# A change to a kernel

A Trainium2 kernel in raw Bass. Each change is traced through the code before it is run; then its result is given, and at the end why.

## The inputs

From the reference program:

~~~python
kernel_name = 'mk_pixart_resid_d1_seqx_r4_71a25c'
~~~

The reference program's inputs, by name, type and shape:

~~~text
x: float32 [4, 512, 512]
ctx_2048: float32 [4, 512, 512]
itok_B_779_1933: int32 [4]
L0_ffn_gate_w: float32 [8, 512]
L0_ffn_w1: float32 [8, 512, 352]
L0_ffn_w2: float32 [8, 352, 512]
L0_ffn_w3: float32 [8, 512, 352]
L0_ffn_sw1: float32 [512, 352]
L0_ffn_sw2: float32 [352, 512]
L0_ffn_sw3: float32 [512, 352]
~~~

## The kernel

This version passes the check below. Parts that the changes do not touch are left out, as marked.

~~~python
from contextlib import ExitStack
import numpy as np
import concourse.bass as bass
from concourse import mybir
ALU = mybir.AluOpType
ACT = mybir.ActivationFunctionType
AX = mybir.AxisListType
F32 = mybir.dt.float32
F32R = mybir.dt.float32r
BF16 = mybir.dt.bfloat16
I32 = mybir.dt.int32
U32 = mybir.dt.uint32
P = 128
EPS = 1e-5
HEADS = 8
DH = 64
SCALE = 1.0 / (DH ** 0.5 * float(np.log(20)))
def part_sum(part):
    return 32 if part == 2 else 16
def load_part(sp, weights, part, w, landed):
    f = weights["f"][part]
    if part < 2:
        sp.dma_start(f[:, :, :], w.rearrange("(c p) h -> p c h", p=P)).then_inc(landed, 16)
        return
    m = f.shape[1] - 1
    rows = w.shape[0]
    sp.dma_start(f[:, 0:m, :], w[0:m * P].rearrange("(m p) n -> p m n", p=P)).then_inc(landed, 16)
    sp.dma_start(f[0:rows - m * P, m, :], w[m * P:rows]).then_inc(landed, 16)
def split_high(nc, weights, part, p, made):
    f, hi = weights["f"][part], weights["hi"][p][part]
    if part < 2:
        nc.scalar.activation(hi[:, :, :], f[:, :, :], ACT.Copy).then_inc(made, 1)
        return
    m, r = f.shape[1] - 1, weights["last_rows"]
    nc.scalar.activation(hi[:, 0:m, :], f[:, 0:m, :], ACT.Copy).then_inc(made, 1)
    nc.scalar.activation(hi[0:r, m, :], f[0:r, m, :], ACT.Copy).then_inc(made, 1)
def split_low(nc, weights, part, p, made):
    f, hi, lo = weights["f"][part], weights["hi"][p][part], weights["lo"][p][part]
    if part < 2:
        nc.vector.tensor_tensor(lo[:, :, :], f[:, :, :], hi[:, :, :].bitcast(F32), ALU.subtract).then_inc(made, 1)
        return
    m, r = f.shape[1] - 1, weights["last_rows"]
    nc.vector.tensor_tensor(lo[:, 0:m, :], f[:, 0:m, :], hi[:, 0:m, :].bitcast(F32), ALU.subtract).then_inc(made, 1)
    nc.vector.tensor_tensor(lo[0:r, m, :], f[0:r, m, :], hi[0:r, m, :].bitcast(F32), ALU.subtract).then_inc(made, 1)
def attention_block(nc, ctx, dims, dram, keep):
    B, C, L = dims["B"], dims["C"], dims["L"]
    NH = B * HEADS
    NT = B * C // P
    KC = L // P
    def sb(name, shape, dt=F32):
        return ctx.enter_context(nc.sbuf_tensor(name, shape, dt))
    def sem(name):
        return ctx.enter_context(nc.semaphore(name))
    x1, xt = keep["x1"], keep["xt"]
    ident, ones_f = keep["ident"], keep["ones_f"]
    gate_t, logits_t, weights = keep["gate_t"], keep["logits_t"], keep["weights"]
    E, H = dims["E"], dims["H"]
    xd = [sb(f"xd{p}", [P, L]) for p in range(2)]
    kd = [sb(f"kd{p}", [P, L]) for p in range(2)]
    k_rows = [sb(f"k_rows{p}", [P, 4, P]) for p in range(2)]
    q_f = sb("q_f", [DH, L])
    q_hi = [sb(f"q_hi{p}", [P, L], F32R) for p in range(2)]
    q_lo = [sb(f"q_lo{p}", [P, L], F32R) for p in range(2)]
    k_hl = [sb(f"k_hl{p}", [P, L], F32R) for p in range(2)]
    k_h1 = [sb(f"k_h1{p}", [P, L], F32R) for p in range(2)]
    v_t = [sb(f"v_t{p}", [P, KC, 3, DH]) for p in range(2)]
    probs = [sb(f"probs{p}", [P, KC, L]) for p in range(2)]
    diag = sb("diag", [P, KC, P], F32R)
    numer = sb("numer", [P, L])
    sums_t = sb("sums_t", [P, L])
    recip_col = sb("recip_col", [P, L // 32])
    recip = sb("recip", [P, L])
    attn = sb("attn", [P, L])
    x_hat = [sb(f"x_hat{p}", [P, L]) for p in range(2)]
    gate_sb = sb("gate_sb", [E, L])
    neg_ident = sb("neg_ident", [P, P])
    ones_r = sb("ones_r", [P, P], F32R)
    zeros_f = sb("zeros_f", [P, L])
    stats = [sb(f"stats{p}", [P, 6]) for p in range(2)]
    mv = [sb(f"mv{p}", [P, 2]) for p in range(2)]
    rstd = [sb(f"rstd{p}", [P, 2]) for p in range(2)]
    var_e = sb("var_e", [P, 1])
    minus_half = sb("minus_half", [P, 1])
    stats2 = sb("stats2", [P, 6])
    mv2 = sb("mv2", [P, 2])
    rstd2 = sb("rstd2", [P, 2])
    qmax = [sb(f"qmax{p}", [P, KC]) for p in range(2)]
    len_i = sb("len_i", [P, B], I32)
    len_f = sb("len_f", [P, B])
    len_ln = sb("len_ln", [P, B])
    s_pair = sb("s_pair", [P, NH // 2])
    ps_max = ctx.enter_context(nc.psum_tensor("ps_max", [P, 2, L], F32))
    ps_s = ctx.enter_context(nc.psum_tensor("ps_s", [P, KC, L], F32))
    ps_o = ctx.enter_context(nc.psum_tensor("ps_o", [P, L], F32))
    ps_t = ctx.enter_context(nc.psum_tensor("ps_t", [P, KC, P], F32))
    len_landed = sem("len_landed")
    x1_landed = sem("x1_landed")
    x_landed = [sem(f"x_landed{p}") for p in range(2)]
    k_landed = [sem(f"k_landed{p}") for p in range(2)]
    rows_landed = [sem(f"k_rows_landed{p}") for p in range(2)]
    pad_stored = sem("pad_stored")
    ident_zero = sem("ident_zero")
    ident_made = sem("ident_made")
    consts_made = sem("consts_made")
    len_cast = sem("len_cast")
    len_logged = sem("len_logged")
    scale_made = sem("scale_made")
    stats_raw = sem("stats_raw")
    stats_made = sem("stats_made")
    rstd_step = sem("rstd_step")
    rstd_made = sem("rstd_made")
    qhi_made = sem("qhi_made")
    khi_made = sem("khi_made")
    kh1_made = sem("kh1_made")
    qf_made = sem("qf_made")
    qlo_made = sem("qlo_made")
    klo_made = sem("klo_made")
    max_ready = sem("max_ready")
    max_taken = sem("max_taken")
    diag_made = sem("diag_made")
    row_ready = sem("row_ready")
    row_made = sem("row_made")
    v_made = sem("v_made")
    s_ready = sem("s_ready")
    exp_done = sem("exp_done")
    pv_done = sem("pv_done")
    numer_made = sem("numer_made")
    sums_turned = sem("sums_turned")
    recip_made = sem("recip_made")
    attn_made = sem("attn_made")
    x1_made = sem("x1_made")
    stats2_raw = sem("stats2_raw")
    stats2_made = sem("stats2_made")
    rstd2_made = sem("rstd2_made")
    xhat_made = sem("xhat_made")
    xhat_stored = sem("xhat_stored")
    xt_ready = sem("xt_ready")
    xt_made = sem("xt_made")
    gate_landed = sem("gate_landed")
    gate_turned = sem("gate_turned")
    gate_made = sem("gate_made")
    logits_ready = sem("logits_ready")
    logits_made = sem("logits_made")
    w_landed = [sem(f"shared_w{n}_landed") for n in (1, 3, 2)]
    whi_made = sem("shared_whi_made")
    wlo_made = sem("shared_wlo_made")
    pool_passed, act_passed, dve_passed, sp_passed = (sem(f"{e}_passed") for e in ("pool", "act", "dve", "sp"))
    x_rows = dram["x"].rearrange("b (h d) l -> (b h) d l", d=DH)
    c_rows = dram["ctx"].rearrange("b (h d) l -> (b h) d l", d=DH)
    xn_rows = dram["xn"]
    k_pairs = dram["ctx"].rearrange("b (i g j) (a f) -> (b i) a j g f", g=4, j=32, a=4)
    head_rows = [slice(0, DH), slice(DH, P)]
    def within(i, p, ahead=0):
        return not isinstance(i, int) or 0 <= 2 * i + p + ahead < NH
    block = ctx.enter_context(nc.Block("attention"))
    @block.sync
    def _(sp):
        def load(i, b):
            for p in range(2):
                if not isinstance(i, int) or i >= 1:
                    heads = 2 * i + (p - 1)
                    if not isinstance(i, int):
                        heads = sp.snap(heads)
                    sp.wait_ge(klo_made, heads)
                    sp.wait_ge(kh1_made, heads)
                    sp.wait_ge(qlo_made, heads)
                    sp.sem_inc(sp_passed, 1)
                for half in head_rows:
                    sp.dma_start(xd[p][half, :], x_rows[2 * i + p]).then_inc(x_landed[p], 16)
                for half in head_rows:
                    sp.dma_start(kd[p][half, :], c_rows[2 * i + p]).then_inc(k_landed[p], 16)
            if not isinstance(i, int) or i >= 2:
                pairs = i - 1 if isinstance(i, int) else sp.snap(i - 1)
                sp.wait_ge(v_made, pairs)
                sp.sem_inc(sp_passed, 1)
            for a in range(4):
                sp.dma_start(k_rows[b][a * 32:(a + 1) * 32, :, :], k_pairs[i, a]).then_inc(rows_landed[b], 16)
        def store(t, b):
            sp.wait_ge(xhat_made, t + 1)
            sp.dma_start(xn_rows[bass.ts(t, P), :], x_hat[b][:, :]).then_inc(xhat_stored, 16)
        load(0, 0)
        sp.dma_start(len_i[:, :], dram["lengths"].partition_broadcast(P)).then_inc(len_landed, 16)
        sp.dma_start(gate_sb[:, :], dram["gate"]).then_inc(gate_landed, 16)
        load(1, 1)
        sp.dma_start(x1[:, :, :], dram["x"].rearrange("b (t p) l -> p (b t) l", p=P)).then_inc(x1_landed, 16)
        sp.wait_ge(consts_made, 1)
        sp.dma_start(xn_rows[NT * P:NT * P + P, :], zeros_f[:, :]).then_inc(pad_stored, 16)
        sp.dma_start(dram["out"][NT * P:NT * P + P, :], zeros_f[:, :]).then_inc(pad_stored, 16)
        load(2, 0)
        load(3, 1)
        for n, w in enumerate((dram["sw1"], dram["sw3"], dram["sw2"])):
            load_part(sp, weights, n, w, w_landed[n])
        with sp.Fori(0, (NT - 4) // 2) as k:
            for b in range(2):
                load(k * 2 + (4 + b), b)
                store(k * 2 + b, b)
        for t in range(NT - 4, NT):
            store(t, t % 2)
        sp.wait_ge(xhat_stored, 16 * NT)
        sp.wait_ge(pad_stored, 32)
    @block.gpsimd
    def _(pool):
        nc.gpsimd.memset(ident[:, :], 0.0).then_inc(ident_zero, 1)
        pool.wait_ge(ident_zero, 1)
        nc.gpsimd.affine_select(out=ident[:, :], in_=ident[:, :], compare_op=ALU.not_equal, fill=1.0, base=0,
                                pattern=[[-1, P]], channel_multiplier=1).then_inc(ident_made, 1)
        nc.gpsimd.memset(minus_half[:, :], -0.5).then_inc(ident_zero, 1)
        pool.wait_ge(ident_zero, 2)
        def inverse_sigma(made, count, mean_var, out):
            nc.gpsimd.tensor_scalar(var_e[:, :], mean_var[:, 1:2], EPS, None, ALU.add).then_inc(rstd_step, 1)
            pool.wait_ge(rstd_step, count * 2 + 1)
            nc.gpsimd.tensor_tensor(out[:, 0:1], var_e[:, :], minus_half[:, :], ALU.pow).then_inc(rstd_step, 1)
            pool.wait_ge(rstd_step, count * 2 + 2)
            pool.sem_inc(pool_passed, 1)
            nc.gpsimd.tensor_scalar(out[:, 1:2], mean_var[:, 0:1], out[:, 0:1], -1.0, ALU.mult,
                                    ALU.mult).then_inc(made, 1)
        def queries(i, p, calls):
            pool.wait_ge(stats_made, 2 * i + p + 1)
            pool.sem_inc(pool_passed, 1)
            inverse_sigma(rstd_made, calls, mv[p], rstd[p])
            pool.wait_ge(rstd_made, 2 * i + p + 1)
            pool.sem_inc(pool_passed, 1)
            nc.gpsimd.tensor_scalar(q_f[:, :], xd[p][0:DH, :], rstd[p][0:DH, 0:1], rstd[p][0:DH, 1:2], ALU.mult,
                                    ALU.add).then_inc(qf_made, 1)
            pool.wait_ge(qhi_made, 2 * i + p + 1)
            pool.wait_ge(qf_made, 2 * i + p + 1)
            nc.gpsimd.tensor_tensor(q_lo[p][0:DH, :], q_f[:, :], q_hi[p][0:DH, :].bitcast(F32),
                                    ALU.subtract).then_inc(qlo_made, 1)
            pool.wait_ge(qlo_made, 2 * i + p + 1)
            pool.sem_inc(pool_passed, 1)
        def add_attention(i):
            pool.wait_ge(attn_made, i + 1)
            nc.gpsimd.tensor_tensor(x1[:, i, :], x1[:, i, :], attn[:, :], ALU.add).then_inc(x1_made, 1)
            pool.wait_ge(x1_made, i + 1)
            pool.sem_inc(pool_passed, 1)
        def tile_sigma(t, calls):
            pool.wait_ge(stats2_made, t + 1)
            pool.sem_inc(pool_passed, 1)
            inverse_sigma(rstd2_made, calls, mv2, rstd2)
        for n in range(3):
            queries(n // 2, n % 2, n)
        pool.wait_ge(x1_landed, 16)
        def pair(i, calls):
            later = within(i, 0, 3)
            if later:
                queries(i + 1, 1, calls)
            if not isinstance(i, int) or i >= 1:
                add_attention(i - 1)
            if within(i, 0, 4):
                queries(i + 2, 0, calls + 1)
            if not isinstance(i, int) or i >= 1:
                tile_sigma(i - 1, calls + 2 if within(i, 0, 4) else calls + 1 if later else calls)
        pair(0, 3)
        with pool.Fori(1, NT - 2) as i:
            pair(i, i * 3 + 2)
        calls = (NT - 2) * 3 + 2
        pair(NT - 2, calls)
        pair(NT - 1, calls + 2)
        add_attention(NT - 1)
        tile_sigma(NT - 1, calls + 3)
    @block.scalar
    def _(act):
        def highs(i, p):
            act.wait_ge(k_landed[p], 32 * (i + 1))
            if not isinstance(i, int) or i >= 1:
                act.wait_ge(s_ready, 2 * (2 * i + p - 1))
            nc.scalar.activation(k_hl[p][:, :], kd[p][:, :], ACT.Copy).then_inc(khi_made, 1)
            act.wait_ge(rstd_made, 2 * i + p + 1)
            act.wait_ge(x_landed[p], 32 * (i + 1))
            nc.scalar.activation(q_hi[p][:, :], xd[p][:, :], ACT.Identity, scale=rstd[p][:, 0:1],
                                 bias=rstd[p][:, 1:2]).then_inc(qhi_made, 1)
            nc.scalar.activation(k_h1[p][0:DH, :], kd[p][0:DH, :], ACT.Copy).then_inc(kh1_made, 1)
        def max_row(i, p):
            act.wait_ge(row_ready, 2 * i + p + 1)
            nc.scalar.activation(q_lo[p][DH:DH + 1, :], ps_max[DH:DH + 1, 0, :], ACT.Copy).then_inc(row_made, 1)
        def exponents(i, p):
            if not isinstance(i, int) or i >= 1:
                act.wait_ge(pv_done, 2 * i + p - 1)
            for half in range(2):
                c = slice(half * KC // 2, (half + 1) * KC // 2)
                act.wait_ge(s_ready, 2 * (2 * i + p) + half + 1)
                act.sem_inc(act_passed, 1)
                nc.scalar.activation(probs[p][:, c, :], ps_s[:, c, :], ACT.Exp,
                                     scale=s_pair[:, bass.ts(i, 1)]).then_inc(exp_done, 1)
        def numerators(i, p):
            act.wait_ge(pv_done, 2 * i + p + 1)
            if not isinstance(i, int) or i >= 1:
                act.wait_ge(attn_made, i)
            rows = head_rows[p]
            nc.scalar.activation(numer[rows, :], ps_o[rows, :], ACT.Copy).then_inc(numer_made, 1)
        def tile_high(t):
            act.wait_ge(xt_ready, t + 1)
            nc.scalar.activation(xt[:, :, bass.ts(t, P)], ps_t[:, :, :], ACT.Copy).then_inc(xt_made, 1)
        def step(i, p, b):
            if within(i, p, -1):
                numerators(*((i - 1, 1) if p == 0 else (i, 0)))
            if within(i, p, 1):
                exponents(*((i, 1) if p == 0 else (i + 1, 0)))
            if p and (not isinstance(i, int) or i >= 2):
                tile_high(i - 2)
            if within(i, p, 3):
                highs(*((i + 1, 1) if p == 0 else (i + 2, 0)))
            if within(i, p, 2):
                max_row(i + 1, p)
        def weights_high(part):
            act.wait_ge(w_landed[part], part_sum(part))
            split_high(nc, weights, part, 0, whi_made)
        act.wait_ge(consts_made, 1)
        highs(0, 0)
        act.wait_ge(len_cast, 1)
        nc.scalar.activation(len_ln[:, :], len_f[:, :], ACT.Ln).then_inc(len_logged, 1)
        highs(0, 1)
        act.wait_ge(gate_turned, 1)
        nc.scalar.activation(gate_t[:, :, :], ps_t[:, :, 0:E], ACT.Copy).then_inc(gate_made, 1)
        max_row(0, 0)
        act.wait_ge(scale_made, 1)
        exponents(0, 0)
        highs(1, 0)
        max_row(0, 1)
        for i in range(4):
            step(i, 0, i % 2)
            step(i, 1, i % 2)
        with act.Fori(0, (NT - 6) // 2) as k:
            for b in range(2):
                step(k * 2 + (4 + b), 0, b)
                step(k * 2 + (4 + b), 1, b)
        step(NT - 2, 0, 0)
        step(NT - 2, 1, 0)
        weights_high(0)
        step(NT - 1, 0, 1)
        weights_high(1)
        step(NT - 1, 1, 1)
        weights_high(2)
        numerators(NT - 1, 1)
        tile_high(NT - 2)
        for q in range(dims["early_logits"]):
            act.wait_ge(logits_ready, q + 1)
            nc.scalar.activation(logits_t[:, bass.ts(q, L)], ps_max[0:E, q % 2, :], ACT.Copy).then_inc(logits_made, 1)
        tile_high(NT - 1)
    @block.vector
    def _(dve):
        nc.vector.memset(zeros_f[:, :], 0.0).then_inc(consts_made, 1)
        nc.vector.memset(ones_f[:, :], 1.0)
        for b in range(2):
            last = nc.vector.memset(v_t[b][:, :, 1, :], 1.0)
        last.then_inc(consts_made, 1)
        dve.wait_ge(consts_made, 2)
        nc.vector.tensor_copy(ones_r[:, :], ones_f[:, :])
        for p in range(2):
            nc.vector.tensor_copy(q_lo[p][DH:96, :], zeros_f[DH:96, :])
            nc.vector.tensor_copy(k_h1[p][DH:96, :], zeros_f[DH:96, :]).then_inc(consts_made, 1)
        dve.wait_ge(consts_made, 4)
        for p in range(2):
            nc.vector.tensor_scalar(k_h1[p][DH:DH + 1, :], zeros_f[DH:DH + 1, :], 1.0, None,
                                    ALU.add).then_inc(consts_made, 1)
        dve.wait_ge(ident_made, 1)
        nc.vector.tensor_scalar(neg_ident[:, :], ident[:, :], -1.0, None, ALU.mult).then_inc(consts_made, 1)
        def head_stats(i, p):
            dve.wait_ge(x_landed[p], 32 * (i + 1))
            nc.vector.bn_stats(stats[p][:, :], xd[p][:, :]).then_inc(stats_raw, 1)
            if not isinstance(i, int) or i >= 1:
                dve.wait_ge(rstd_made, 2 * i + p - 1)
            dve.wait_ge(stats_raw, 2 * i + p + 1)
            dve.sem_inc(dve_passed, 1)
            nc.vector.bn_aggr(mv[p][:, :], stats[p][:, :]).then_inc(stats_made, 1)
        def key_low(i, p):
            dve.wait_ge(khi_made, 2 * i + p + 1)
            nc.vector.tensor_tensor(k_hl[p][DH:P, :], kd[p][DH:P, :], k_hl[p][DH:P, :].bitcast(F32),
                                    ALU.subtract).then_inc(klo_made, 1)
        def values(i, b, turns):
            dve.wait_ge(rows_landed[b], 64 * (turns + 1))
            if not isinstance(i, int) or i >= 2:
                dve.wait_ge(pv_done, 2 * i - 2)
            for p in range(2):
                last = nc.vector.transpose(v_t[b][:, :, 2 * p, :].rearrange("p c (g j) -> p g c j", g=2),
                                           k_rows[b][:, 2 * p:2 * p + 2, :].rearrange("p g (j c) -> p g c j", c=KC))
            last.then_inc(v_made, 1)
        def take_max(i, p, half):
            dve.wait_ge(max_ready, 2 * (2 * i + p) + half + 1)
            nc.vector.tensor_reduce(qmax[p][:, 2 * half:2 * half + 2], ps_max[:, :, :], AX.X,
                                    ALU.max).then_inc(max_taken, 1)
        def spread_max(i, p):
            dve.wait_ge(max_taken, 2 * (2 * i + p) + 2)
            if not isinstance(i, int) or i >= 1 or p:
                dve.wait_ge(row_ready, 2 * i + p)
            nc.vector.tensor_tensor(diag[:, :, :], neg_ident[:, :].unsqueeze(1).to_broadcast([P, KC, P]),
                                    qmax[p][:, :].unsqueeze(2).to_broadcast([P, KC, P]),
                                    ALU.mult).then_inc(diag_made, 1)
        def turn_sums(i, p):
            dve.wait_ge(pv_done, 2 * i + p + 1)
            if not isinstance(i, int) or i >= 1:
                dve.wait_ge(recip_made, 2 * i - 1)
            nc.vector.transpose(sums_t[head_rows[p], :], ps_o[head_rows[1 - p], :]).then_inc(sums_turned, 1)
        def normalize(i):
            dve.wait_ge(sums_turned, 2 * i + 2)
            nc.vector.reciprocal(recip_col[:, :],
                                 sums_t[:, :].rearrange("p (b c) -> p b c", c=32)[:, :, 0]).then_inc(recip_made, 1)
            dve.wait_ge(recip_made, 2 * i + 1)
            nc.vector.transpose(recip[:, :],
                                recip_col[:, :].unsqueeze(2).to_broadcast([P, L // 32, 32])).then_inc(recip_made, 1)
            dve.wait_ge(recip_made, 2 * i + 2)
            dve.wait_ge(numer_made, 2 * i + 2)
            if not isinstance(i, int) or i >= 1:
                dve.wait_ge(x1_made, i)
            nc.vector.tensor_tensor(attn[:, :], numer[:, :], recip[:, :], ALU.mult).then_inc(attn_made, 1)
        def tile_stats(t):
            dve.wait_ge(x1_made, t + 1)
            nc.vector.bn_stats(stats2[:, :], x1[:, t, :]).then_inc(stats2_raw, 1)
            dve.wait_ge(stats2_raw, t + 1)
            dve.sem_inc(dve_passed, 1)
            nc.vector.bn_aggr(mv2[:, :], stats2[:, :]).then_inc(stats2_made, 1)
        def tile_norm(t, b):
            dve.wait_ge(rstd2_made, t + 1)
            if not isinstance(t, int) or t >= 1:
                dve.wait_ge(xhat_stored, 16 * t)
            if not isinstance(t, int) or t >= 2:
                dve.wait_ge(xt_ready, t - 1)
            nc.vector.tensor_scalar(x_hat[b][:, :], x1[:, t, :], rstd2[:, 0:1], rstd2[:, 1:2], ALU.mult,
                                    ALU.add).then_inc(xhat_made, 1)
        head_stats(0, 0)
        key_low(0, 0)
        head_stats(0, 1)
        dve.wait_ge(len_landed, 16)
        nc.vector.tensor_copy(len_f[:, :], len_i[:, :]).then_inc(len_cast, 1)
        take_max(0, 0, 0)
        key_low(0, 1)
        take_max(0, 0, 1)
        spread_max(0, 0)
        dve.wait_ge(len_logged, 1)
        nc.vector.tensor_scalar(s_pair[:, :].rearrange("p (b h) -> p b h", b=B),
                                len_ln[:, :].unsqueeze(2).to_broadcast([P, B, HEADS // 2]), SCALE, None,
                                ALU.mult).then_inc(scale_made, 1)
        values(0, 0, 0)
        take_max(0, 1, 0)
        take_max(0, 1, 1)
        spread_max(0, 1)
        head_stats(1, 0)
        key_low(1, 0)
        def step(i, p, b, turns):
            if within(i, p, -1):
                turn_sums(*((i - 1, 1) if p == 0 else (i, 0)))
            if within(i, p, 2):
                take_max(i + 1, p, 0)
            if within(i, p, 3):
                head_stats(*((i + 1, 1) if p == 0 else (i + 2, 0)))
            if within(i, p, 2):
                take_max(i + 1, p, 1)
                spread_max(i + 1, p)
            if within(i, p, 3):
                key_low(*((i + 1, 1) if p == 0 else (i + 2, 0)))
            if p == 0 and within(i, p, -1):
                normalize(i - 1)
                if within(i, p, -4):
                    tile_norm(i - 2, b)
            if p == 0 and within(i, p, 2):
                values(i + 1, 1 - b, turns + b)
            if p and within(i, p, -2):
                tile_stats(i - 1)
        for i in range(4):
            step(i, 0, i % 2, i // 2)
            step(i, 1, i % 2, i // 2)
        with dve.Fori(0, (NT - 6) // 2) as k:
            for b in range(2):
                step(k * 2 + (4 + b), 0, b, k + 2)
                step(k * 2 + (4 + b), 1, b, k + 2)
        def weights_low(part):
            dve.wait_ge(whi_made, part + 1)
            split_low(nc, weights, part, 0, wlo_made)
        step(NT - 2, 0, 0, NT // 2 - 1)
        step(NT - 2, 1, 0, NT // 2 - 1)
        step(NT - 1, 0, 1, NT // 2 - 1)
        weights_low(0)
        step(NT - 1, 1, 1, NT // 2 - 1)
        tile_norm(NT - 2, 0)
        weights_low(1)
        turn_sums(NT - 1, 1)
        normalize(NT - 1)
        dve.wait_ge(whi_made, 4)
        weights_low(2)
        tile_stats(NT - 1)
        tile_norm(NT - 1, 1)
    @block.tensor
    def _(pe):
        def max_scores(i, p, half):
            pe.wait_ge(klo_made, 2 * i + p + 1)
            pe.wait_ge(qhi_made, 2 * i + p + 1)
            if half or p or not isinstance(i, int) or i >= 1:
                pe.wait_ge(max_taken, 2 * (2 * i + p) + half)
            if half == 0 and (p or not isinstance(i, int) or i >= 1):
                pe.wait_ge(row_made, 2 * i + p)
            for j in range(2):
                last = nc.tensor.matmul(ps_max[:, j, :], q_hi[p][:, bass.ts(2 * half + j, P)], k_hl[p][:, :],
                                        start=True, stop=True)
            last.then_inc(max_ready, 1)
        def spread_row(i, p):
            pe.wait_ge(diag_made, 2 * i + p + 1)
            nc.tensor.matmul(ps_max[:, 0, :], ones_r[:, :], diag[:, :, :], start=True,
                             stop=True).then_inc(row_ready, 1)
        def chunk_keys(k, c, rows):
            return k[0:rows, c:L:KC]
        def scores(i, p):
            if p or not isinstance(i, int) or i >= 1:
                pe.wait_ge(exp_done, 2 * (2 * i + p))
            for c in range(KC):
                nc.tensor.matmul(ps_s[:, c, :], chunk_keys(k_hl[p], c, P), q_hi[p][:, :], start=True, stop=False)
            pe.wait_ge(row_made, 2 * i + p + 1)
            pe.wait_ge(kh1_made, 2 * i + p + 1)
            pe.wait_ge(qlo_made, 2 * i + p + 1)
            for c in range(KC):
                last = nc.tensor.matmul(ps_s[:, c, :], chunk_keys(k_h1[p], c, 96), q_lo[p][0:96, :],
                                        start=False, stop=True)
                if c % 2:
                    last.then_inc(s_ready, 1)
        def weigh_values(i, p, b, chunks):
            for c in chunks:
                if c == 0:
                    pe.wait_ge(v_made, i + 1)
                    if p or not isinstance(i, int) or i >= 1:
                        pe.wait_ge(numer_made, 2 * i + p)
                        pe.wait_ge(sums_turned, 2 * i + p)
                if c % 2 == 0:
                    pe.wait_ge(exp_done, 2 * (2 * i + p) + c // 2 + 1)
                last = nc.tensor.matmul(ps_o[:, :], v_t[b][:, c, p:p + 2, :], probs[p][:, c, :], start=c == 0,
                                        stop=c == KC - 1)
            if KC - 1 in chunks:
                last.then_inc(pv_done, 1)
        def turn_tile(t, b):
            pe.wait_ge(xhat_made, t + 1)
            if not isinstance(t, int) or t >= 1:
                pe.wait_ge(xt_made, t)
            for c in range(KC):
                last = nc.tensor.transpose(ps_t[:, c, :], x_hat[b][:, bass.ts(c, P)], ident[:, :])
            last.then_inc(xt_ready, 1)
        def step(i, p, b, turns):
            if within(i, p, 1):
                scores(*((i, 1) if p == 0 else (i + 1, 0)))
            if within(i, p, 2):
                max_scores(i + 1, p, 0)
            if p and within(i, p, -4):
                turn_tile(i - 2, b)
            weigh_values(i, p, b, [0])
            if within(i, p, 2):
                max_scores(i + 1, p, 1)
            weigh_values(i, p, b, [1, 2, 3])
            if within(i, p, 2):
                spread_row(i + 1, p)
        pe.wait_ge(ident_made, 1)
        pe.wait_ge(consts_made, 7)
        max_scores(0, 0, 0)
        pe.wait_ge(gate_landed, 16)
        for c in range(KC):
            last = nc.tensor.transpose(ps_t[:, c, 0:E], gate_sb[:, bass.ts(c, P)], ident[0:E, 0:E])
        last.then_inc(gate_turned, 1)
        max_scores(0, 0, 1)
        spread_row(0, 0)
        scores(0, 0)
        max_scores(0, 1, 0)
        max_scores(0, 1, 1)
        spread_row(0, 1)
        for i in range(4):
            step(i, 0, i % 2, i // 2)
            step(i, 1, i % 2, i // 2)
        with pe.Fori(0, (NT - 6) // 2) as k:
            for b in range(2):
                step(k * 2 + (4 + b), 0, b, k + 2)
                step(k * 2 + (4 + b), 1, b, k + 2)
        for i in range(NT - 2, NT):
            step(i, 0, i % 2, i // 2)
            step(i, 1, i % 2, i // 2)
        turn_tile(NT - 2, 0)
        pe.wait_ge(row_made, NH)
        for q in range(dims["early_logits"]):
            pe.wait_ge(xt_made, (q + 1) * (L // P))
            for c in range(KC):
                last = nc.tensor.matmul(ps_max[0:E, q % 2, :], gate_t[:, c, :], xt[:, c, bass.ts(q, L)], start=c == 0,
                                        stop=c == KC - 1)
            last.then_inc(logits_ready, 1)
        turn_tile(NT - 1, 1)
def experts_block(nc, ctx, dims, dram, keep):
    T, L, E, H = dims["T"], dims["L"], dims["E"], dims["H"]
    NT = T // P
    GROUP = 2 * P
    NS = T // GROUP
    NX = 2 * T // GROUP + E - 1
    KC = L // P
    MH = -(-H // P)
    HR = [min(P, H - m * P) for m in range(MH)]
    assert NS == 8 and NX % 2 == 1 and KC == 4 and MH == 3 and E == 8
    def sb(name, shape, dt=F32):
        return ctx.enter_context(nc.sbuf_tensor(name, shape, dt))
    def ps(name, shape, dt=F32):
        return ctx.enter_context(nc.psum_tensor(name, shape, dt))
    def sem(name):
        return ctx.enter_context(nc.semaphore(name))
# ... lines 595 to 622 left out
    before = sb("before", [P, E])
# ... lines 624 to 647 left out
    S = {n: sem(n) for n in names}
# ... lines 649 to 652 left out
    LAST = NS + NX - 1
    def at_least(v, bound):
        return not isinstance(v, int) or v >= bound
    def at_most(v, bound):
        return not isinstance(v, int) or v <= bound
    def run(eng, step, between=None):
        for G in range(2):
            step(G, G)
            if between is not None and G == 0:
                between()
        with eng.Fori(1, (NS - 2) // 2) as k:
# ... lines 664 to 673 left out
    def _(sp):
        def load(k, w, parts):
            for part in parts:
                if k is not None and at_least(k, 2):
                    if part < 2:
                        sp.wait_ge(S["upper_lo_made"], 2 * k - 3 + part)
                    else:
                        sp.wait_ge(S["lower_lo_made"], 2 * k - 2)
                load_part(sp, weights, part, w[part], w_landed[part])
        def load_group(s, parts):
            e = sp.value_load(group_e[0:1, bass.ds(s, 1)], min_val=0, max_val=E - 1)
            load(s + 1, [dram["w1"][e], dram["w3"][e], dram["w2"][e]], parts)
        def store(t):
            sp.wait_ge(S["y_taken"], t + 1)
            sp.dma_start(out[bass.ts(t, P), :], x1[:, t, :]).then_inc(S["out_stored"], 16)
# ... lines 689 to 704 left out
        load_group(NX - 1, (2,))
    @block.gpsimd
    def _(pool):
        nc.gpsimd.memset(upper[:, :], 1.0).then_inc(S["upper_zero"], 1)
        pool.wait_ge(S["upper_zero"], 1)
        nc.gpsimd.affine_select(out=upper[:, :], in_=upper[:, :], compare_op=ALU.is_gt, fill=0.0, base=0,
                                pattern=[[1, P]], channel_multiplier=-1).then_inc(S["upper_made"], 1)
        nc.gpsimd.iota(iota_e[:, :], [[1, E]], base=0, channel_multiplier=0,
                       allow_small_or_imprecise_dtypes=True).then_inc(S["iota_made"], 1)
        nc.gpsimd.iota(iota_g[:, :], [[1, NX + 1]], base=0, channel_multiplier=0,
                       allow_small_or_imprecise_dtypes=True).then_inc(S["iota_made"], 1)
        nc.gpsimd.iota(entry[:, :, :, 0], [[P, NT], [0, 2]], base=0, channel_multiplier=1).then_inc(S["entry_iota"], 1)
        nc.gpsimd.iota(table[:, :, 0], [[0, 2 * NX]], base=T, channel_multiplier=1).then_inc(S["entry_iota"], 1)
        nc.gpsimd.iota(table[:, :, 1], [[0, 2 * NX]], base=0, channel_multiplier=0).then_inc(S["entry_iota"], 1)
        pool.wait_ge(S["entry_iota"], 3)
        table_dram = slot_table.rearrange("(g p) w -> p g w", p=P)
# ... lines 721 to 724 left out
        for i in range(NT):
            for j in range(2):
                nc.gpsimd.indirect_dma_start(
                    slot_table, bass.IndirectOffsetOnAxis(ap=dest[:, j, i:i + 1], axis=0), entry[:, i, j, :],
                    None).then_inc(S["table_filled"], 16)
# ... lines 730 to 732 left out
        def slots_for(s, slots, made):
            if not isinstance(s, int):
                pool.sem_inc(S["gather_passed"], 1)
            nc.gpsimd.tensor_copy(slots[:, :, :], table[:, bass.ts(s, 2), :]).then_inc(made, 1)
        def fetch(s, p):
            if at_least(s, 2):
                pool.wait_ge(S["turned"], 2 * (s - 1))
            slots_for(s, slots_in[p], S["ins_made"])
            pool.wait_ge(S["ins_made"], s + 1)
            pool.sem_inc(S["gather_passed"], 1)
            for j in range(2):
                nc.gpsimd.indirect_dma_start(
                    x_rows[:, 2 * p + j, :], None, xn,
                    bass.IndirectOffsetOnAxis(ap=slots_in[p][:, j, 0:1], axis=0)).then_inc(x_landed[p], 16)
        def add(s, p):
            for j in range(2):
                pool.wait_ge(S["y_taken"], 2 * (NS + s) + j + 1)
                if j or at_least(s, 1):
                    pool.wait_ge(S["add_done"], 16 * (2 * s + j))
                pool.sem_inc(S["gather_passed"], 1)
                nc.gpsimd.indirect_dma_start(
                    out, bass.IndirectOffsetOnAxis(ap=slots_out[p][:, j, 0:1], axis=0), y_sb[j][:, :], None,
                    compute_op=ALU.add).then_inc(S["add_done"], 16)
        def step(s, p):
            add(s, p)
            if at_most(s, NX - 4):
                fetch(s + 3, 1 - p)
            if at_most(s, NX - 3):
                pool.wait_ge(S["add_done"], 32 * (s + 1))
                slots_for(s + 2, slots_out[p], S["outs_made"])
# ... lines 763 to 776 left out
    def _(act):
        def split_x(G, b, j, s=None):
            if at_least(G, 2):
                act.wait_ge(S["hu_ready"], 3 * (G - 1))
            if s is None:
                source = xt[:, :, bass.ds(G * GROUP + j * P, P)]
            else:
                act.wait_ge(S["turned"], 2 * s + j + 1)
                source = ps_x[j][:, :, :]
            nc.scalar.activation(x_hi[b][:, :, bass.ts(j, P)], source, ACT.Copy).then_inc(S["xhi_made"], 1)
        def gate(G, m):
            act.wait_ge(S["hu_ready"], 3 * G + m + 1)
            if at_least(G, 1):
                act.wait_ge(S["gf_made"], 3 * G + m - 2)
            nc.scalar.activation(silu[0:HR[m], m, :], ps_h[m][0:HR[m], 0, :], ACT.Silu).then_inc(S["silu_made"], 1)
        def weight_y(G, s, p):
            for j in range(2):
                act.wait_ge(S["y_ready"], 2 * G + j + 1)
                act.wait_ge(S["outs_made"], s + 1)
                if at_least(s, 1):
                    act.wait_ge(S["add_done"], 16 * (2 * s - 1 + j))
                nc.scalar.activation(y_sb[j][:, :], ps_y[j][:, :], ACT.Copy,
                                     scale=slots_out[p][:, j, 1:2].bitcast(F32)).then_inc(S["y_taken"], 1)
        def upper_high(k, p, part):
            act.wait_ge(S["hu_ready"], 3 * (k + (NS - 2)))
            act.wait_ge(w_landed[part], 16 * k)
            split_high(nc, weights, part, p, S["upper_hi_made"])
        def lower_high(k, p):
            act.wait_ge(S["y_ready"], 2 * (k + (NS - 2)))
            act.wait_ge(w_landed[2], 32 * k)
            split_high(nc, weights, 2, p, S["lower_hi_made"])
# ... lines 808 to 818 left out
        def step(G, b, s=None, h=None):
            routed_2 = s is not None and at_least(s, -2) and at_most(s, NX - 3)
            if routed_2:
                upper_high(s + 3, 1 - b, 0)
                upper_high(s + 3, 1 - b, 1)
            if at_most(G, LAST - 1):
                gate(G + 1, 0)
            if s is not None and at_least(s, 0):
                weight_y(G, s, b)
            if s is None:
                for j in range(2):
                    split_x(G + 2, b, j)
            elif routed_2:
                for j in range(2):
                    split_x(G + 2, b, j, s + 2)
            if s is not None and at_least(s, -1) and at_most(s, NX - 2):
                lower_high(s + 2, b)
            if at_most(G, LAST - 1):
                gate(G + 1, 1)
                gate(G + 1, 2)
        run(act, step)
    @block.vector
    def _(dve):
        def split_x(G, b, j, s=None):
            dve.wait_ge(S["xhi_made"], 2 * G + j + 1)
            source = xt[:, :, bass.ds(G * GROUP + j * P, P)] if s is None else ps_x[j][:, :, :]
            nc.vector.tensor_tensor(x_lo[b][:, :, bass.ts(j, P)], source, x_hi[b][:, :, bass.ts(j, P)].bitcast(F32),
                                    ALU.subtract).then_inc(S["xlo_made"], 1)
        def hidden(G, m):
            r = HR[m]
            dve.wait_ge(S["silu_made"], 3 * G + m + 1)
            nc.vector.tensor_tensor(g_f[0:r, m, :], silu[0:r, m, :], ps_h[m][0:r, 1, :],
                                    ALU.mult).then_inc(S["gf_made"], 1)
            dve.wait_ge(S["gf_made"], 3 * G + m + 1)
            if at_least(G, 1):
                dve.wait_ge(S["y_ready"], 2 * G)
            nc.vector.tensor_copy(g_hi[0:r, m, :], g_f[0:r, m, :]).then_inc(S["ghi_made"], 1)
            dve.wait_ge(S["ghi_made"], 3 * G + m + 1)
            nc.vector.tensor_tensor(g_lo[0:r, m, :], g_f[0:r, m, :], g_hi[0:r, m, :].bitcast(F32),
                                    ALU.subtract).then_inc(S["glo_made"], 1)
        def add_x1(G):
            for j in range(2):
                dve.wait_ge(S["y_ready"], 2 * G + j + 1)
                t = G * 2 + j
                nc.vector.tensor_tensor(x1[:, t, :], ps_y[j][:, :], x1[:, t, :], ALU.add).then_inc(S["y_taken"], 1)
        def upper_low(k, p, part):
            dve.wait_ge(S["upper_hi_made"], 2 * k - 1 + part)
            split_low(nc, weights, part, p, S["upper_lo_made"])
        def lower_low(k, p):
            dve.wait_ge(S["lower_hi_made"], 2 * k)
            split_low(nc, weights, 2, p, S["lower_lo_made"])
# ... lines 870 to 904 left out
        def places():
# ... lines 906 to 908 left out
            def routed(ins):
                steps[0] += 1
                ins.then_inc(S["route_step"], 1)
                dve.wait_ge(S["route_step"], steps[0])
# ... lines 913 to 916 left out
            routed(nc.vector.tensor_copy(before[:, 1:E], running[:, 0:E - 1, NT - 1]))
            routed(nc.vector.tensor_tensor(count[:, :], running[:, :, NT - 1], before[:, :], ALU.subtract))
            routed(nc.vector.tensor_scalar(need[:, :], count[:, :], 1.0 / GROUP, 0.5 - 0.5 / GROUP, ALU.mult, ALU.add))
            routed(nc.vector.tensor_scalar(need_up[:, :], need[:, :], 8388608.0, None, ALU.add))
# ... lines 921 to 925 left out
            nc.vector.tensor_scalar(group_e[:, :], group_f[:, :], float(E - 1), None, ALU.min).then_inc(S["group_made"], 1)
            routed(nc.vector.tensor_tensor(starts[:, :], ends[:, :], need[:, :], ALU.subtract))
            routed(nc.vector.scalar_tensor_tensor(starts[:, :], starts[:, :], float(GROUP), before[:, :], ALU.mult,
                                                  ALU.subtract))
            routed(nc.vector.tensor_tensor(place_a[:, :, :].rearrange("p e i -> p (e i)"),
                                           running[:, :, :].rearrange("p e i -> p (e i)"), totals, ALU.subtract))
            routed(nc.vector.tensor_tensor(place_a[:, :, :], place_a[:, :, :], ranks, ALU.add))
            routed(nc.vector.tensor_tensor(place_a[:, :, :], place_a[:, :, :],
# ... lines 934 to 939 left out
        def step(G, b, s=None, h=None):
            routed_2 = s is not None and at_least(s, -2) and at_most(s, NX - 3)
            if routed_2:
                upper_low(s + 3, 1 - b, 0)
                upper_low(s + 3, 1 - b, 1)
            if s is None or not at_least(s, 0):
                add_x1(G)
            if at_most(G, LAST - 1):
                hidden(G + 1, 0)
            if s is None:
                for j in range(2):
                    split_x(G + 2, b, j)
            elif routed_2:
                for j in range(2):
                    split_x(G + 2, b, j, s + 2)
            if s is not None and at_least(s, -1) and at_most(s, NX - 2):
                lower_low(s + 2, b)
            if at_most(G, LAST - 1):
                hidden(G + 1, 1)
                hidden(G + 1, 2)
# ... lines 960 to 968 left out
    def _(pe):
# ... lines 970 to 1000 left out
        def turn(s, h, p):
            pe.wait_ge(x_landed[p], 32 * (h + 1))
            for j in range(2):
                if at_least(s, 1):
                    pe.wait_ge(S["xlo_made"], 2 * (s + NS) + j - 1)
                for c in range(KC):
                    last = nc.tensor.transpose(ps_x[j][:, c, :], x_rows[:, 2 * p + j, bass.ts(c, P)], ident[:, :])
                last.then_inc(S["turned"], 1)
# ... lines 1009 to 1019 left out
        def count_ranks():
            pe.wait_ge(S["either_made"], 1)
            pe.wait_ge(S["upper_made"], 1)
            pe.wait_ge(S["consts_set"], 1)
            by_expert = either[:, :, :].rearrange("p i e -> p e i")
            nc.tensor.matmul(ps_r[:, 1, :], upper[:, :], by_expert, start=True, stop=True)
            nc.tensor.matmul(ps_r[:, 2, :], ones_b[:, :], by_expert, start=True, stop=True).then_inc(S["ranks_ready"], 1)
        def step(G, b, s=None, h=None):
            routed, routed_1 = s is not None and at_least(s, 0), s is not None and at_least(s, -1)
            set_1 = (s + 2, b) if routed_1 else (None, 0)
            if at_most(G, LAST - 1):
                up(G + 1, 1 - b, [0], *set_1)
            if isinstance(G, int) and G == 0:
                count_ranks()
            down(G, *((s + 1, 1 - b) if routed else (None, 0)))
            if s is not None and at_least(s, -2) and at_most(s, NX - 3):
                turn(s + 2, h + 1, b)
            if at_most(G, LAST - 1):
                up(G + 1, 1 - b, [1, 2], *set_1)
        run(pe, step)
def build(nc, ins, out):
    x = ins["x"]
    B, C, L = x.shape
    E, _, H = ins["L0_ffn_w1"].shape
    T = B * C
    NT = T // P
    NX = 2 * T // (2 * P) + E - 1
    dims = {"B": B, "C": C, "L": L, "T": T, "E": E, "H": H, "routed_scale": 2.5, "early_logits": 2}
    dram = {
# ... lines 1049 to 1051 left out
        "xn": nc.dram_tensor("xn", (T + P, L), F32, kind="Internal").ap(),
        "slots": nc.dram_tensor("slots", (NX * 2 * P, 2), U32, kind="Internal").ap(),
    }
    with ExitStack() as common:
        def sb(name, shape, dt=F32):
            return common.enter_context(nc.sbuf_tensor(name, shape, dt))
# ... lines 1058 to 1062 left out
        KC, MH = L // P, -(-H // P)
# ... lines 1064 to 1070 left out
_INS = ['x', 'ctx_2048', 'itok_B_779_1933', 'L0_ffn_gate_w', 'L0_ffn_w1', 'L0_ffn_w2', 'L0_ffn_w3', 'L0_ffn_sw1',
        'L0_ffn_sw2', 'L0_ffn_sw3']
def kernel(**inputs):
# ... lines 1074 to 1077 left out
    for name in _INS:
        a = np.ascontiguousarray(inputs[name])
        arrays[f"in_{name}_dram"] = a
        aps[name] = nc.dram_tensor(f"in_{name}_dram", a.shape, mybir.dt.from_np(a.dtype), kind="ExternalInput").ap()
    shape = inputs["x"].shape
    rows = shape[0] * shape[1]
    out = nc.dram_tensor("out_0_dram", (rows + P, shape[2]), F32, kind="ExternalOutput").ap()
# ... lines 1085 to 1088 left out
~~~

## The check

Each version is built for the chip and then run in the instruction-level simulator with its race detector on. The run must end, and the outputs must be finite and agree with the reference within bounds. A version can fail by a data race, a semaphore race, a deadlock, NaN or inf, wrong values, a read of memory that it has not written, or a refusal by the build. The simulator fills memory that was never written with NaN and refuses most reads of bytes that still belong to an earlier tile.

## Change 1, to the kernel above

~~~diff
--- before.py
+++ after.py
@@ -162,8 +162,8 @@
                     if not isinstance(i, int):
                         heads = sp.snap(heads)
                     sp.wait_ge(klo_made, heads)
+                    sp.wait_ge(qlo_made, heads)
                     sp.wait_ge(kh1_made, heads)
-                    sp.wait_ge(qlo_made, heads)
                     sp.sem_inc(sp_passed, 1)
                 for half in head_rows:
                     sp.dma_start(xd[p][half, :], x_rows[2 * i + p]).then_inc(x_landed[p], 16)
@@ -218,6 +218,9 @@
             pool.wait_ge(stats_made, 2 * i + p + 1)
             pool.sem_inc(pool_passed, 1)
             inverse_sigma(rstd_made, calls, mv[p], rstd[p])
+            pool.wait_ge(khi_made, 2 * i + p + 1)
+            nc.gpsimd.tensor_tensor(k_hl[p][DH:P, :], kd[p][DH:P, :], k_hl[p][DH:P, :].bitcast(F32),
+                                    ALU.subtract).then_inc(klo_made, 1)
             pool.wait_ge(rstd_made, 2 * i + p + 1)
             pool.sem_inc(pool_passed, 1)
             nc.gpsimd.tensor_scalar(q_f[:, :], xd[p][0:DH, :], rstd[p][0:DH, 0:1], rstd[p][0:DH, 1:2], ALU.mult,
@@ -226,6 +229,7 @@
             pool.wait_ge(qf_made, 2 * i + p + 1)
             nc.gpsimd.tensor_tensor(q_lo[p][0:DH, :], q_f[:, :], q_hi[p][0:DH, :].bitcast(F32),
                                     ALU.subtract).then_inc(qlo_made, 1)
+            pool.wait_ge(klo_made, 2 * i + p + 1)
             pool.wait_ge(qlo_made, 2 * i + p + 1)
             pool.sem_inc(pool_passed, 1)
         def add_attention(i):
@@ -363,10 +367,6 @@
             dve.wait_ge(stats_raw, 2 * i + p + 1)
             dve.sem_inc(dve_passed, 1)
             nc.vector.bn_aggr(mv[p][:, :], stats[p][:, :]).then_inc(stats_made, 1)
-        def key_low(i, p):
-            dve.wait_ge(khi_made, 2 * i + p + 1)
-            nc.vector.tensor_tensor(k_hl[p][DH:P, :], kd[p][DH:P, :], k_hl[p][DH:P, :].bitcast(F32),
-                                    ALU.subtract).then_inc(klo_made, 1)
         def values(i, b, turns):
             dve.wait_ge(rows_landed[b], 64 * (turns + 1))
             if not isinstance(i, int) or i >= 2:
@@ -418,12 +418,10 @@
             nc.vector.tensor_scalar(x_hat[b][:, :], x1[:, t, :], rstd2[:, 0:1], rstd2[:, 1:2], ALU.mult,
                                     ALU.add).then_inc(xhat_made, 1)
         head_stats(0, 0)
-        key_low(0, 0)
         head_stats(0, 1)
         dve.wait_ge(len_landed, 16)
         nc.vector.tensor_copy(len_f[:, :], len_i[:, :]).then_inc(len_cast, 1)
         take_max(0, 0, 0)
-        key_low(0, 1)
         take_max(0, 0, 1)
         spread_max(0, 0)
         dve.wait_ge(len_logged, 1)
@@ -435,7 +433,6 @@
         take_max(0, 1, 1)
         spread_max(0, 1)
         head_stats(1, 0)
-        key_low(1, 0)
         def step(i, p, b, turns):
             if within(i, p, -1):
                 turn_sums(*((i - 1, 1) if p == 0 else (i, 0)))
@@ -446,13 +443,11 @@
             if within(i, p, 2):
                 take_max(i + 1, p, 1)
                 spread_max(i + 1, p)
-            if within(i, p, 3):
-                key_low(*((i + 1, 1) if p == 0 else (i + 2, 0)))
             if p == 0 and within(i, p, -1):
                 normalize(i - 1)
                 if within(i, p, -4):
                     tile_norm(i - 2, b)
-            if p == 0 and within(i, p, 2):
+            if p and within(i, p, 1):
                 values(i + 1, 1 - b, turns + b)
             if p and within(i, p, -2):
                 tile_stats(i - 1)
~~~

### Trace

1. The diff, hunk by hunk.
- Hunk 1 (sync, `load`): swaps the waits on `qlo_made` and `kh1_made`, same `heads`.
- Hunk 2 (gpsimd, `queries`): adds a wait on `khi_made` and the subtract into `k_hl[p][DH:P, :]`, incrementing `klo_made`.
- Hunk 3 (gpsimd): adds a wait on `klo_made` at the end of `queries`.
- Hunks 4 to 6 (vector): remove `key_low`, its `khi_made` wait and its three prologue calls.
- Hunk 7 (vector, `step`): removes the looped `key_low`; moves `values(i + 1, ...)` from p == 0 to p == 1 (`v_t`, `k_rows`, `rows_landed`, `pv_done`, `v_made`).

2. Sizes. `NS == 8` and `GROUP = 256` give T = 2048 and NT = 16; KC = 4 gives L = 512. The head index is h = 2i + p, 32 heads.

3. Hunk 1. Both waits still precede the DMAs on the same queue with the same counts. Nothing changes in what they guard.

4. Is the new gpsimd instruction legal? `k_hl` and `kd` are `sbuf_tensor`s, so no PSUM is touched. All three operands start at partition 64. The neighbouring gpsimd subtract writes `q_lo`, also F32R, with an F32 bitcast input, so the dtype form is already accepted on this engine. The partition start 64 is the new element: the Trainium skill, page "GPSIMD Engine Reference", gives core k partitions 16k to 16k+15, so cores 4 to 7 serve these on their own lanes.

5. Are its reads ordered? `highs(h)` writes all of `k_hl[p]` with `.then_inc(khi_made, 1)` after `act.wait_ge(k_landed[p], 32 * (i + 1))`. `pool.wait_ge(khi_made, 2 * i + p + 1)` therefore covers both the copy and the `kd` landing. The earlier PE readers of `k_hl[p]` (head h-2) are closed by `act.wait_ge(s_ready, 2 * (2 * i + p - 1))` ahead of that copy.

6. Does `klo_made` count as before? `queries` runs for heads 0, 1, 2, then `pair(i)` runs 2i+3 and 2i+4; `pair(14)` runs 31 only, `pair(15)` none. That is one increment per head in order, 32 in all. `max_scores` waits h+1 and `load` waits h-1 before overwriting `kd[p]`. Hunk 3 holds the next increment until this one has landed. The neighbours, `inverse_sigma` and the `q_f` instruction, share no bytes with the subtract.

7. Does the `khi_made` wait on gpsimd close a cycle? In `highs(h)` the `k_hl` copy comes before `act.wait_ge(rstd_made, h+1)`, and `inverse_sigma` is issued before the new wait. `queries(h)` already waits on `qhi_made` h+1, which ACT raises later in the same `highs(h)`. The new wait is met earlier than one that exists, so it adds no edge.

8. What goes with `key_low` on DVE? Only `dve.wait_ge(khi_made, ...)`. The following DVE work has its own waits: `take_max` on `max_ready`, `head_stats` on `x_landed`, `rstd_made` and `stats_raw`, `normalize` on `sums_turned`. `xd[p]` reload against `bn_stats`: `qlo_made` follows `stats_made` on gpsimd, unchanged. `klo_made` now also follows `stats_made` h+1. In the prologue `head_stats(0,0)` and `head_stats(0,1)` precede `take_max(0,0,0)`, so heads 0 and 1 have their statistics in time.

9. Hunk 7, counts. At p = 1, `within(i, 1, 1)` is 2i+2 < 32, so i = 0..14 and `values(1..15)` run, as before. `b` and `turns` are the same for both p: i = 0 gives `values(1, 1, 0)`, wait 64; i = 1 gives `values(2, 0, 1)`, wait 128; i = 14 gives `values(15, 1, 7)`, wait 512. Each matches the loads into `k_rows`. The wait `pv_done` ≥ 2i'-2 for `values(i')` is 2i, already passed by `turn_sums(i, 0)` (2i+1).

10. Does PE starve for `v_made`? PE `step(i+1, 0)` waits `v_made` ≥ i+2 in `weigh_values`. Before `values(i+1)`, DVE `step(i, 1)` runs `turn_sums(2i)`, both `take_max(2i+3)`, `head_stats(2i+4)` and `spread_max(2i+3)`. The PE parts come from PE `step(i, 0)` and `step(i, 1)`, which need `v_made` ≥ i+1 only. That side closes; the `x_landed` wait in `head_stats` remains.

11. The SP order. `load(i, b)` issues `xd` and `kd` for both heads, then for i ≥ 2 blocks at `sp.wait_ge(v_made, pairs)` with pairs = i-1. So the DMA of `xd[0]` in `load(i+2)` follows the wait `v_made` ≥ i in `load(i+1)`. `head_stats(i+2, 0)` in DVE `step(i, 1)` needs that DMA. `v_made` reaches i after `values(i-1)`, run in `step(i-2, 1)`. Trips: `head_stats(2,0)` needs `load(2)`'s first DMAs, no `v_made` wait before; `head_stats(3,0)` in `step(1,1)` needs `v_made` ≥ 1 from the prologue; `head_stats(4,0)` in `step(2,1)` needs ≥ 2, from `step(0,1)`. No cycle.

12. The stores in the loop. The order is `load(j)`, `store(j-4)`, `load(j+1)`. `load(j)` ends with `v_made` ≥ j-1, from `values(j-2)`, now in DVE `step(j-3, 1)`. `store(j-4)` needs `tile_norm(j-4)` in `step(j-2, 0)`. `tile_norm(t)` waits `xhat_stored` ≥ 16t, that is `store(t-1)`, issued after `load(t+3)`, which needs `values(t+1)` in `step(t, 1)`; `tile_norm(t)` sits in `step(t+2, 0)`, later. `load(t+3)` also needs `klo_made` ≥ 2t+6, head 2t+5, with statistics from `step(t+1, 0)` and `highs` in ACT `step(t+1, 0)`; the `qlo_made` wait there has the same source. `head_stats(j+1, 0)` in `step(j-1, 1)` follows `store(j-4)`'s producer. For j = 15: `values(13)` in `step(12, 1)`, closed.

13. Gpsimd order against DVE and PE. `max_scores(h)` now depends on gpsimd reaching `queries(h)`. `highs(h)` already needed `rstd_made` from that call for `qhi_made`, and the subtract follows with only the `khi_made` wait between. PE waits on nothing further down the gpsimd stream.

14. `v_t[1-b]` write against PE reads: last read by heads 2i-2 and 2i-1, covered by `pv_done` ≥ 2i. `k_rows` reload stays behind `v_made`. `tile_stats(i-1)` follows with its own `x1_made` wait.

15. Semaphore ambiguity. `klo_made` now has gpsimd as sole incrementer. Increments are separated by hunk 3's self-wait and the `sem_inc(pool_passed, 1)` after it. SP's wait for h-1: increment h+1 needs `kd` of head h, loaded after that wait, and increment h may land unordered with a ≥ wait, a single-source monotone count. `khi_made` h+2 needs `s_ready` 2h, reached without gpsimd passing its wait? `highs(h+1)` follows `highs(h)`'s later instructions; gpsimd's wait at h+1 is again a monotone count from ACT alone, met by one defined increment.

16. Weighing. No deadlock, race or value change was found: the subtract has the same fp32 operands. The riskiest new access is the gpsimd read-modify-write of `k_hl[p][DH:P, :]`, closed by `pool.wait_ge(khi_made, 2 * i + p + 1)` before and `pe.wait_ge(klo_made, 2 * i + p + 1)` after. The residual risk lies in how the race detector treats the unpaired new wait. The forecast is a pass.

Verdict before the run: it passes the check (chance of passing: 77 in 100).

### Result

The version failed with a data race.

~~~text
RaceCondition: Serialization hazard (Pool instruction with Q7 core 4 reading SBUF partitions 64-79 then Pool instruction with Q7 core 0 reading SBUF partitions 64-79): the earlier instruction is Pool instruction #11 and engine Pool is only synchronized with Pool instructions through #10 when the current instruction issues; two Q7 cores both reading, or both writing, the same 16 SBUF partitions at the same time can corrupt data and hang the Pool engine (seen on trn2 hardware). Make the Pool engine wait for the earlier instruction's completion before it issues the current one.
Earlier instruction:
I-302 :  PL TensorScalarPtr out=[dt.float32@rstd0_set+1:[[2, 128], [1, 1]]] in=[dt.float32@mv0_set:[[2, 128], [1, 1]], dt.float32@rstd0_set:[[2, 128], [1, 1]], -1] op0=AluOpType.mult reverse0=False op1=AluOpType.mult reverse1=False apply_transpose=False is_tensor_scalar_addr=False is_scalar_tensor_tensor=False is_tensor_tensor_scan=False negate_second_output=False  update:S[rstd_made]++1
Current instruction:
I-304 :  PL TensorTensor wait:S[khi_made]>=1 out=[dt.float32r@k_hl0_set+32768:[[512, 64], [1, 512]]] in=[dt.float32@kd0_set+32768:[[512, 64], [1, 512]], dt.float32@k_hl0_set+32768:[[512, 64], [1, 512]]] op=AluOpType.subtract  update:S[klo_made]++1
~~~

## Trying a fix

The message pairs Pool #11, the last `tensor_scalar` of `inverse_sigma` (I-302, `rstd_made`), with the new subtract I-304. I-302 spans 128 partitions from 0, so its Q7 core 4 reads 64-79. Cores are counted from an operand's start partition; `k_hl[p][DH:P, :]` and `kd[p][DH:P, :]` start at 64, so core 0 reads 64-79. The wait on `rstd_step` covers only #10, and `khi_made` comes from ACT before its `rstd_made` wait. Core 0 may thus enter I-304 while core 4 is in I-302. The added subtract, placed ahead of the `rstd_made` wait, set this off. A repair that leaves the subtract on Pool behind #11 must put #11's completion before the subtract. The existing wait supplies it when moved up, with no new semaphore. The wait on `klo_made` already closes the subtract against later full-width Pool work.

~~~diff
--- before.py
+++ after.py
@@ -219,9 +219,9 @@
             pool.sem_inc(pool_passed, 1)
             inverse_sigma(rstd_made, calls, mv[p], rstd[p])
+            pool.wait_ge(rstd_made, 2 * i + p + 1)
+            pool.sem_inc(pool_passed, 1)
             pool.wait_ge(khi_made, 2 * i + p + 1)
             nc.gpsimd.tensor_tensor(k_hl[p][DH:P, :], kd[p][DH:P, :], k_hl[p][DH:P, :].bitcast(F32),
                                     ALU.subtract).then_inc(klo_made, 1)
-            pool.wait_ge(rstd_made, 2 * i + p + 1)
-            pool.sem_inc(pool_passed, 1)
             nc.gpsimd.tensor_scalar(q_f[:, :], xd[p][0:DH, :], rstd[p][0:DH, 0:1], rstd[p][0:DH, 1:2], ALU.mult,
                                     ALU.add).then_inc(qf_made, 1)
~~~

The `rstd_made` wait now completes #11 on all cores before the subtract issues. The following `q_f` and `q_lo` instructions start at partition 0 with 64 rows, so their cores 0 to 3 touch 0-63 while the subtract's touch 64-127. Counts do not change, and the moved wait depends only on Pool's own work, so it adds no cycle. A second fault, in the moved `values` or in semaphore ordering, could still have been hidden; a pass is likelier. Chance of passing: 85 in 100.

The patched version passed the check.

The run confirms that the reported pair is closed and that no second fault in the change fails the check; the patched version was not run on a chip. The patch cures the fault by real order on the Pool queue. It gives up only the overlap of the subtract with the end of `inverse_sigma`. No run tested the moved `values` or the swapped waits alone.

## Why change 1 failed

The deciding rule comes from the message: two Q7 cores must not both read, or both write, the same 16 SBUF partitions at once, even where no bytes are shared.

In the passing kernel the subtract ran on DVE, and `pool.wait_ge(rstd_made, 2 * i + p + 1)` directly followed `inverse_sigma`.

On trn2 such a meeting has been seen to corrupt data and hang the engine, as the message says; whether the cores meet depends on timing, and this version was not run on a chip.

The trace in hindsight. Step 6 went wrong: "The neighbours, `inverse_sigma` and the `q_f` instruction, share no bytes with the subtract." The bytes are indeed not shared, but that does not settle the order between Pool instructions. Step 4 had said "cores 4 to 7 serve these on their own lanes", which the message contradicts. It called the partition start new, then closed it without heeding its cited page's warning that consecutive Pool instructions are no barrier between cores.

The printed code showed the gap. The subtract is the only printed gpsimd compute instruction of the attention block that starts at partition `DH`. Step 7 noted that the `k_hl` copy precedes ACT's `rstd_made` wait, from which it follows that `khi_made` says nothing about the end of `inverse_sigma`. Step 13 noted that the subtract follows "with only the `khi_made` wait between", but read it for deadlock alone. Its line "PE waits on nothing further down the gpsimd stream" is also too broad, since `scores` waits on `qlo_made`, though that wait is old and the message does not concern it.

Step 16 was wrong to find no race and to call the subtract closed by the `khi_made` wait in front of it. The `klo_made` wait of hunk 3, kept in the patched version, holds later full-width Pool work behind the subtract. The counts in steps 6, 9, 11 and 12 recount correctly, and the run of the patched version showed no second fault.

To carry over. Count the Q7 cores of each Pool compute instruction from the start partition of its operands. Where an earlier Pool instruction that may still be running reads, or writes, the same 16 partitions through a different core than a later one that does the same, the queue must wait for the earlier one's completion before it issues the later one, even if the two share no bytes. Where the same core serves those partitions in both, this rule asks for no wait. An instruction inserted between a Pool instruction and its self-wait is not ordered by that wait.
